# Start-up order of the one-hot look-ups, per-table ready semaphores, and the PE keep-warm filler on the last tile

A Trainium2 kernel in raw Bass, reviewed for correctness before it was run.

## The reference

~~~python
import numpy as np
import jax
import jax.numpy as jnp
def _softmax(x, axis=-1):
    return jax.nn.softmax(x, axis=axis)
def _gelu(x):
    return jax.nn.gelu(x, approximate=True)
def _silu(x):
    return jax.nn.silu(x)
def _sigmoid(x):
    return jax.nn.sigmoid(x)
def _layernorm(x, axis=-1, eps=1e-05):
    m = jnp.mean(x, axis=axis, keepdims=True)
    v = jnp.var(x, axis=axis, keepdims=True)
    return (x - m) / jnp.sqrt(v + eps)
def _scatter_add(tgt, idx, src, axis=0):
    return tgt.at[idx].add(src)
def _segment_sum(src, seg, n):
    return jax.ops.segment_sum(src, seg, n)
kernel_name = 'mk_dlrm_tower_d1_rec_r8_ae8f63'
def setup_inputs(seed: int=0):
    np.random.seed(seed)
    _w = jnp.asarray
    def _rec_inputs():
        import jax
        import jax.numpy as jnp
        _tk = jax.random.key(seed)
        dense_ctx = jax.random.normal(jax.random.fold_in(_tk, 190), (512, 16), jnp.float32)
        ids = jnp.stack([jax.random.randint(jax.random.fold_in(_tk, 200 + f), (512,), 0, v, jnp.int32) for f, v in enumerate([1000, 125000, 12500, 1000, 12500, 1250, 1000, 12500, 1250, 1000, 1250, 1250, 12500, 12500, 1000, 12500, 1250, 1000, 1250, 12500, 1000, 1000, 12500, 1000, 1000, 1000, 1000])], axis=1)
        tbl_0 = 0.05 * jax.random.normal(jax.random.fold_in(_tk, 500 + 0), (1000, 128), jnp.float32)
        tbl_1 = 0.05 * jax.random.normal(jax.random.fold_in(_tk, 500 + 1), (125000, 128), jnp.float32)
        tbl_2 = 0.05 * jax.random.normal(jax.random.fold_in(_tk, 500 + 2), (12500, 128), jnp.float32)
        tbl_3 = 0.05 * jax.random.normal(jax.random.fold_in(_tk, 500 + 3), (1000, 128), jnp.float32)
        tbl_4 = 0.05 * jax.random.normal(jax.random.fold_in(_tk, 500 + 4), (12500, 128), jnp.float32)
        tbl_5 = 0.05 * jax.random.normal(jax.random.fold_in(_tk, 500 + 5), (1250, 128), jnp.float32)
        tbl_6 = 0.05 * jax.random.normal(jax.random.fold_in(_tk, 500 + 6), (1000, 128), jnp.float32)
        tbl_7 = 0.05 * jax.random.normal(jax.random.fold_in(_tk, 500 + 7), (12500, 128), jnp.float32)
        tbl_8 = 0.05 * jax.random.normal(jax.random.fold_in(_tk, 500 + 8), (1250, 128), jnp.float32)
        tbl_9 = 0.05 * jax.random.normal(jax.random.fold_in(_tk, 500 + 9), (1000, 128), jnp.float32)
        tbl_10 = 0.05 * jax.random.normal(jax.random.fold_in(_tk, 500 + 10), (1250, 128), jnp.float32)
        tbl_11 = 0.05 * jax.random.normal(jax.random.fold_in(_tk, 500 + 11), (1250, 128), jnp.float32)
        tbl_12 = 0.05 * jax.random.normal(jax.random.fold_in(_tk, 500 + 12), (12500, 128), jnp.float32)
        tbl_13 = 0.05 * jax.random.normal(jax.random.fold_in(_tk, 500 + 13), (12500, 128), jnp.float32)
        tbl_14 = 0.05 * jax.random.normal(jax.random.fold_in(_tk, 500 + 14), (1000, 128), jnp.float32)
        tbl_15 = 0.05 * jax.random.normal(jax.random.fold_in(_tk, 500 + 15), (12500, 128), jnp.float32)
        tbl_16 = 0.05 * jax.random.normal(jax.random.fold_in(_tk, 500 + 16), (1250, 128), jnp.float32)
        tbl_17 = 0.05 * jax.random.normal(jax.random.fold_in(_tk, 500 + 17), (1000, 128), jnp.float32)
        tbl_18 = 0.05 * jax.random.normal(jax.random.fold_in(_tk, 500 + 18), (1250, 128), jnp.float32)
        tbl_19 = 0.05 * jax.random.normal(jax.random.fold_in(_tk, 500 + 19), (12500, 128), jnp.float32)
        tbl_20 = 0.05 * jax.random.normal(jax.random.fold_in(_tk, 500 + 20), (1000, 128), jnp.float32)
        tbl_21 = 0.05 * jax.random.normal(jax.random.fold_in(_tk, 500 + 21), (1000, 128), jnp.float32)
        tbl_22 = 0.05 * jax.random.normal(jax.random.fold_in(_tk, 500 + 22), (12500, 128), jnp.float32)
        tbl_23 = 0.05 * jax.random.normal(jax.random.fold_in(_tk, 500 + 23), (1000, 128), jnp.float32)
        tbl_24 = 0.05 * jax.random.normal(jax.random.fold_in(_tk, 500 + 24), (1000, 128), jnp.float32)
        tbl_25 = 0.05 * jax.random.normal(jax.random.fold_in(_tk, 500 + 25), (1000, 128), jnp.float32)
        tbl_26 = 0.05 * jax.random.normal(jax.random.fold_in(_tk, 500 + 26), (1000, 128), jnp.float32)
        _rk = jax.random.fold_in(_tk, 7)
        W_top1 = 0.0521996 * jax.random.normal(jax.random.fold_in(_tk, 801), (367, 512), jnp.float32)
        W_top2 = 0.0441942 * jax.random.normal(jax.random.fold_in(_tk, 802), (512, 256), jnp.float32)
        W_top3 = 0.0625 * jax.random.normal(jax.random.fold_in(_tk, 803), (256, 1), jnp.float32)
        b_top1 = jnp.zeros((512,), jnp.float32)
        b_top2 = jnp.zeros((256,), jnp.float32)
        return (dense_ctx, ids, tbl_0, tbl_1, tbl_2, tbl_3, tbl_4, tbl_5, tbl_6, tbl_7, tbl_8, tbl_9, tbl_10, tbl_11, tbl_12, tbl_13, tbl_14, tbl_15, tbl_16, tbl_17, tbl_18, tbl_19, tbl_20, tbl_21, tbl_22, tbl_23, tbl_24, tbl_25, tbl_26, W_top1, b_top1, W_top2, b_top2, W_top3)
    dense_ctx, ids, tbl_0, tbl_1, tbl_2, tbl_3, tbl_4, tbl_5, tbl_6, tbl_7, tbl_8, tbl_9, tbl_10, tbl_11, tbl_12, tbl_13, tbl_14, tbl_15, tbl_16, tbl_17, tbl_18, tbl_19, tbl_20, tbl_21, tbl_22, tbl_23, tbl_24, tbl_25, tbl_26, W_top1, b_top1, W_top2, b_top2, W_top3 = _rec_inputs()
    def _L0_rec_setup():
        import jax, jax.numpy as jnp
        import numpy as np
        B, F, D = (2048, 27, 128)
        _TRIL_I, _TRIL_J = np.tril_indices(F, k=-1)
        key = jax.random.key(seed)
        features = jax.random.normal(key, (B, F, D), dtype=jnp.float32)
        return {'features': features}
    _L0_rec_all = _L0_rec_setup()
    _L0_rec_in = {k: v for k, v in _L0_rec_all.items() if k in ()}
    del _L0_rec_all
    return {'dense_ctx': dense_ctx, 'ids': ids, 'tbl_0': tbl_0, 'tbl_1': tbl_1, 'tbl_2': tbl_2, 'tbl_3': tbl_3, 'tbl_4': tbl_4, 'tbl_5': tbl_5, 'tbl_6': tbl_6, 'tbl_7': tbl_7, 'tbl_8': tbl_8, 'tbl_9': tbl_9, 'tbl_10': tbl_10, 'tbl_11': tbl_11, 'tbl_12': tbl_12, 'tbl_13': tbl_13, 'tbl_14': tbl_14, 'tbl_15': tbl_15, 'tbl_16': tbl_16, 'tbl_17': tbl_17, 'tbl_18': tbl_18, 'tbl_19': tbl_19, 'tbl_20': tbl_20, 'tbl_21': tbl_21, 'tbl_22': tbl_22, 'tbl_23': tbl_23, 'tbl_24': tbl_24, 'tbl_25': tbl_25, 'tbl_26': tbl_26, 'W_top1': W_top1, 'b_top1': b_top1, 'W_top2': W_top2, 'b_top2': b_top2, 'W_top3': W_top3}
def reference(dense_ctx, ids, tbl_0, tbl_1, tbl_2, tbl_3, tbl_4, tbl_5, tbl_6, tbl_7, tbl_8, tbl_9, tbl_10, tbl_11, tbl_12, tbl_13, tbl_14, tbl_15, tbl_16, tbl_17, tbl_18, tbl_19, tbl_20, tbl_21, tbl_22, tbl_23, tbl_24, tbl_25, tbl_26, W_top1, b_top1, W_top2, b_top2, W_top3):
    import jax
    import jax.numpy as jnp
    def _L0_rec_ref(features):
        import jax, jax.numpy as jnp
        import numpy as np
        B, F, D = (2048, 27, 128)
        _TRIL_I, _TRIL_J = np.tril_indices(F, k=-1)
        xactions = jnp.einsum('bfd,bgd->bfg', features, features)
        activations = xactions[:, _TRIL_I, _TRIL_J]
        return activations
    e = jnp.stack([tbl_0[ids[:, 0]], tbl_1[ids[:, 1]], tbl_2[ids[:, 2]], tbl_3[ids[:, 3]], tbl_4[ids[:, 4]], tbl_5[ids[:, 5]], tbl_6[ids[:, 6]], tbl_7[ids[:, 7]], tbl_8[ids[:, 8]], tbl_9[ids[:, 9]], tbl_10[ids[:, 10]], tbl_11[ids[:, 11]], tbl_12[ids[:, 12]], tbl_13[ids[:, 13]], tbl_14[ids[:, 14]], tbl_15[ids[:, 15]], tbl_16[ids[:, 16]], tbl_17[ids[:, 17]], tbl_18[ids[:, 18]], tbl_19[ids[:, 19]], tbl_20[ids[:, 20]], tbl_21[ids[:, 21]], tbl_22[ids[:, 22]], tbl_23[ids[:, 23]], tbl_24[ids[:, 24]], tbl_25[ids[:, 25]], tbl_26[ids[:, 26]]], axis=1)
    z = _L0_rec_ref(e)
    z = z.reshape(z.shape[0], -1)
    h = jnp.concatenate([z, dense_ctx], axis=1)
    h = jnp.maximum(h @ W_top1 + b_top1, 0.0)
    h = jnp.maximum(h @ W_top2 + b_top2, 0.0)
    y = h @ W_top3
    return y
_drawn_inputs = setup_inputs
def setup_inputs(seed=0):
    import zlib
    import numpy as np
    out = dict(_drawn_inputs(seed))
    spreads = {'b_top1': (0.0, 0.1), 'b_top2': (0.0, 0.1)}
    factors = {}
    for name, (base, spread) in spreads.items():
        noise = np.random.default_rng([zlib.crc32(name.encode()), seed]).standard_normal(out[name].shape)
        drawn = base * np.exp(spread * noise) if base else spread * noise
        out[name] = jnp.asarray(drawn.astype(out[name].dtype))
    for name, factor in factors.items():
        out[name] = (out[name] * factor).astype(out[name].dtype)
    return out
~~~

## The kernel before

This version passed the check below.

~~~python
from contextlib import ExitStack
import concourse.bass as bass
from concourse import mybir
F32 = mybir.dt.float32
F16 = mybir.dt.float16
BF16 = mybir.dt.bfloat16
I32 = mybir.dt.int32
U32 = mybir.dt.uint32
ALU = mybir.AluOpType
ACT = mybir.ActivationFunctionType
P = 128
DMA = 16
FEATURES = 27
GROUP = 4
LOOKED_UP = [range(0, 9, 3), range(14, 20, 3)]
GATHERED = [range(1, 13, 3), range(2, 14, 3), range(9, 21, 3), range(13, 25, 3), range(23, 27), range(20, 22)]
FIRST = ["u0", "u1", "u2", "g0", "u3", "g1", "u4", "g2", "g3", "u5", "g4", "u6"]
LAST_LOOK_UP = 3
KEEP_WARM = 12
SIDE = FEATURES - 1
PER_BANK = 16
CHUNKS = 8
def pair_of(i):
    return i * (i - 1) // 2
def span(group):
    return slice(group[0], group[-1] + 1, group.step)
def build(nc, dense_ctx, ids, tables, W_top1, b_top1, W_top2, b_top2, W_top3, y):
    batch, n_dense = dense_ctx.shape
    d = tables[0].shape[1]
    n_in, n_h1 = W_top1.shape
    n_h2 = W_top2.shape[1]
    pairs = pair_of(FEATURES)
    tiles = batch // P
    k1 = [(k, min(P, n_in - k)) for k in range(0, n_in, P)]
    m1, m2 = n_h1 // P, n_h2 // P
    half1 = m1 // 2
    zt_cut = len(k1) - 1
    k_last = k1[-1][1]
    rounds = P // PER_BANK
    half_rounds = rounds // 2
    assert m2 == 2 and d == P and n_in == pairs + n_dense
    looked_groups = [*LOOKED_UP, GATHERED[-1]]
    looked = [f for group in looked_groups for f in group]
    gathered = [f for group in GATHERED for f in group]
    n_look = len(looked) - len(GATHERED[-1])
    assert sorted(looked[:n_look] + gathered) == list(range(FEATURES))
    rows = tables[looked[0]].shape[0]
    assert all(tables[f].shape[0] == rows for f in looked) and rows % CHUNKS == 0 and rows <= 2048
    V = rows // CHUNKS
    V16 = V // 16 * 16
    dve_banks = (len(GATHERED) + 1) // 2
    act_banks = len(GATHERED) // 2
    n_tables = len(looked)
    last_group = len(GATHERED) - 1
    group_of = [g for g, group in enumerate(looked_groups) for _ in group]
    place_of = [n for group in looked_groups for n in range(len(group))]
    with ExitStack() as ctx:
        def sb(name, shape, dt=F32):
            return ctx.enter_context(nc.sbuf_tensor(name, shape, dt))
        def ps(name, shape):
            return ctx.enter_context(nc.psum_tensor(name, shape, F32))
        def sem(name):
            return ctx.enter_context(nc.semaphore(name))
        ident = sb("ident", [P, P])
        ident16 = sb("ident16", [P, P], F16)
        vocab_col = sb("vocab_col", [V, CHUNKS], I32)
        vocab = sb("vocab", [V, CHUNKS, P], F16)
        ids_all = sb("ids_all", [P, tiles, FEATURES], I32)
        ids16 = sb("ids16", [P, n_tables, tiles], F16)
        ids_row = sb("ids_row", [V, n_tables, batch], F16)
        onehot = sb("onehot", [V, n_tables, CHUNKS, P], BF16)
        tbl = sb("tbl", [V, n_tables, CHUNKS, d])
        rest = sb("rest", [V, n_tables, CHUNKS, d])
        third = sb("third", [V, n_tables, CHUNKS, d], BF16)
        X = sb("X", [P, 2, len(gathered), d])
        ET = sb("ET", [P, P, FEATURES])
        G = sb("G", [SIDE, SIDE, P])
        Z = sb("Z", [P, n_in])
        ZT = sb("ZT", [P, len(k1), P])
        h1T = sb("h1T", [P, m1, P])
        h2T = sb("h2T", [P, m2, P])
        w1 = sb("w1", [P, len(k1), n_h1])
        w2 = sb("w2", [P, m1, n_h2])
        w3 = sb("w3", [P, m2])
        b1 = sb("b1", [P, m1])
        b2 = sb("b2", [P, m2])
        y_sb = sb("y_sb", [P, tiles])
        ps_x = [ps(f"ps_x{i}", [P, GROUP, P]) for i in range(2)]
        ps_l = [ps(f"ps_l{i}", [P, GROUP, P]) for i in range(2)]
        ps_g = [ps(f"ps_g{i}", [P, GROUP, P]) for i in range(2)]
        ps_m = [ps(f"ps_m{i}", [P, GROUP, P]) for i in range(2)]
        ps_z = ps_m[0][:, :, :].rearrange("p a b -> p (a b)")
        ps_zt = ps_m
        ps_h1 = ps_g
        ps_h2 = ps_m
        ps_y = ps_g[0]
        ps_look = [*ps_l, ps_x[last_group % 2]]
        ps_ids = [*ps_x, *ps_l, *ps_g, ps_m[0]]
        def high(x):
            return x.bitcast(BF16)[:, 1::2]
        ident_zero, ident_ready, ident16_ready = sem("ident_zero"), sem("ident_ready"), sem("ident16_ready")
        numbered, vocab_ready = sem("numbered"), sem("vocab_ready")
        ids_in, ids16_ready = sem("ids_in"), sem("ids16_ready")
        ids_spread = sem("ids_spread")
        row_ready = sem("row_ready")
        tbl_in = [sem(f"tbl_in{k}") for k in range(n_tables)]
        rest_ready, third_ready = sem("rest_ready"), sem("third_ready")
        onehot_ready = sem("onehot_ready")
        looked_up = [sem(f"looked_up{k}") for k in range(n_look)]
        x_in = [[sem(f"x_in{b}{g}") for g in range(len(GATHERED))] for b in range(2)]
        dense_in, w1_in, w2_in, small_in = sem("dense_in"), sem("w1_in"), sem("w2_in"), sem("small_in")
        turned = [sem(f"turned{g}") for g in range(len(GATHERED))]
        et_x = [sem("et_x_dve"), sem("et_x_act")]
        et_l = [sem("et_l_dve"), sem("et_l_act")]
        dots = sem("dots")
        g_dve, g_act = sem("g_dve"), sem("g_act")
        z_laid = sem("z_laid")
        z_kept = sem("z_kept")
        z_turned = sem("z_turned")
        zt_dve, zt_act = sem("zt_dve"), sem("zt_act")
        h1_done = sem("h1_done")
        h1_dve, h1_act = sem("h1_dve"), sem("h1_act")
        h2_done = sem("h2_done")
        h2_dve, h2_act = sem("h2_dve"), sem("h2_act")
        y_done, y_kept, y_out = sem("y_done"), sem("y_kept"), sem("y_out")
        dense_tiles = dense_ctx.rearrange("(p t) c -> t p c", t=tiles)
        block = ctx.enter_context(nc.Block())
        @block.sync
        def _(sp):
            sp.dma_start(ids_all[:, :, :], ids.rearrange("(p t) f -> p t f", t=tiles)).then_inc(ids_in, DMA)
            for k, f in enumerate(looked):
                table = tables[f].rearrange("(v c) d -> v (c d)", c=CHUNKS)
                to = tbl[:, k, :, :].rearrange("v c d -> v (c d)")
                sp.dma_start(to[0:V16, :], table[0:V16, :]).then_inc(tbl_in[k], DMA)
                sp.dma_start(to[V16:V, :], table[V16:V, :]).then_inc(tbl_in[k], DMA)
            sp.dma_start(Z[:, pairs:n_in], dense_tiles[0, :, :]).then_inc(dense_in, DMA)
            for c, (k, kn) in enumerate(k1):
                sp.dma_start(w1[0:kn, c, :], W_top1[k:k + kn, :]).then_inc(w1_in, DMA)
            sp.dma_start(w2[:, :, :], W_top2.rearrange("(c p) n -> p c n", p=P)).then_inc(w2_in, DMA)
            with sp.Fori(1, tiles) as t:
                sp.wait_ge(z_turned, t)
                sp.dma_start(Z[:, pairs:n_in], dense_tiles[t, :, :]).then_inc(dense_in, DMA)
            sp.wait_ge(y_kept, tiles)
            sp.dma_start(y.rearrange("(p t) o -> p (t o)", t=tiles), y_sb[:, :]).then_inc(y_out, DMA)
            sp.wait_ge(y_out, DMA)
        @block.gpsimd
        def _(pool):
            pool.memset(ident[:, :], 0.0).then_inc(ident_zero, 1)
            pool.iota(vocab_col[:, :], pattern=[[1, CHUNKS]], base=0, channel_multiplier=CHUNKS).then_inc(numbered, 1)
            pool.wait_ge(ident_zero, 1)
            pool.affine_select(out=ident[:, :], in_=ident[:, :], compare_op=ALU.not_equal, fill=1.0,
                               base=0, pattern=[[-1, P]], channel_multiplier=1).then_inc(ident_ready, 1)
            pool.wait_ge(ids_in, DMA)
            for t in range(tiles):
                q = 0
                for g, group in enumerate(GATHERED if t else GATHERED[:-1]):
                    if t >= 2:
                        pool.wait_ge(turned[g], t - 1)
                    for f in group:
                        pool.indirect_dma_start(
                            out=X[:, t % 2, q, :], out_offset=None, in_=tables[f][:, :],
                            in_offset=bass.IndirectOffsetOnAxis(ap=ids_all[:, t, f:f + 1].bitcast(U32), axis=0),
                        ).then_inc(x_in[t % 2][g], DMA)
                        q += 1
        @block.tensor
        def _(pe):
            def look_up(k, half, t):
                g, n = group_of[k], place_of[k]
                if half == 0:
                    if n == 0 and t:
                        pe.wait_ge(et_l[g], t)
                    if k == n_look:
                        pe.wait_ge(et_x[last_group % 2], last_group // 2)
                    if t == 0:
                        pe.wait_ge(third_ready, k + 1)
                    pe.wait_ge(onehot_ready, (n_tables + (t - 1) * n_look if t else 0) + k + 1)
                for c in range(half * CHUNKS // 2, (half + 1) * CHUNKS // 2):
                    for part, values in enumerate((high(tbl[:, k, c, :]), high(rest[:, k, c, :]), third[:, k, c, :])):
                        last = pe.matmul(ps_look[g][:, n, :], values, onehot[:, k, c, :],
                                         start=(c == 0 and part == 0), stop=(c == CHUNKS - 1 and part == 2))
                if half and k < n_look:
                    last.then_inc(looked_up[k], 1)
                elif half and k == n_tables - 1:
                    last.then_inc(turned[last_group], 1)
            def turn(g, t):
                group = GATHERED[g]
                q = sum(len(x) for x in GATHERED[:g])
                loads = t // 2 + 1 if t % 2 or g < last_group else t // 2
                pe.wait_ge(x_in[t % 2][g], loads * DMA * len(group))
                before = t * (dve_banks, act_banks)[g % 2] + g // 2
                if before:
                    pe.wait_ge(et_x[g % 2], before)
                for n in range(len(group)):
                    last = pe.transpose(ps_x[g % 2][:, n, :], X[:, t % 2, q + n, :], ident[:, :])
                last.then_inc(turned[g], 1)
            def products(t):
                todo = [(k, half) for k in range(n_look) for half in range(2)] if t + 1 < tiles else []
                def look_up_next():
                    if todo:
                        look_up(*todo.pop(0), t + 1)
                    elif t + 1 == tiles:
                        for _ in range(KEEP_WARM):
                            pe.matmul(ps_l[0][:, 0, :], ident16[:, :], ident16[:, :], start=True, stop=True)
                if todo:
                    look_up_next()
                pe.wait_ge(et_x[0], (t + 1) * dve_banks)
                pe.wait_ge(et_x[1], (t + 1) * act_banks)
                pe.wait_ge(et_l[0], t + 1)
                pe.wait_ge(et_l[1], t + 1)
                if t:
                    pe.wait_ge(y_kept, t)
                for r in range(rounds):
                    if r >= 2:
                        pe.wait_ge((g_dve, g_act)[r % 2], t * half_rounds + r // 2)
                    bank = ps_g[r % 2][:, :, :].rearrange("p a b -> p (a b)")
                    for n in range(PER_BANK):
                        p = r * PER_BANK + n
                        last = pe.matmul(bank[0:SIDE, n * SIDE:(n + 1) * SIDE], ET[:, p, 0:SIDE],
                                         ET[:, p, 1:FEATURES], start=True, stop=True)
                    last.then_inc(dots, 1)
                look_up_next()
                pe.wait_ge(g_dve, (t + 1) * half_rounds)
                pe.wait_ge(g_act, (t + 1) * half_rounds)
                for i in range(1, FEATURES):
                    last = pe.transpose(ps_z[:, pair_of(i):pair_of(i + 1)], G[0:i, i - 1, :], ident[0:i, 0:i])
                last.then_inc(z_laid, 1)
                look_up_next()
                pe.wait_ge(z_kept, t + 1)
                pe.wait_ge(dense_in, (t + 1) * DMA)
                for c, (k, kn) in enumerate(k1):
                    bank, slot = (ps_zt[0], c) if c < zt_cut else (ps_zt[1], 0)
                    last = pe.transpose(bank[0:kn, slot, :], Z[:, k:k + kn], ident[:, :])
                last.then_inc(z_turned, 1)
                look_up_next()
                pe.wait_ge(zt_dve, t + 1)
                pe.wait_ge(zt_act, t + 1)
                for m in range(m1):
                    for c, (k, kn) in enumerate(k1):
                        last = pe.matmul(ps_h1[1 - m // half1][:, m % half1, :], w1[0:kn, c, m * P:(m + 1) * P],
                                         ZT[0:kn, c, :], start=(c == 0), stop=(c == len(k1) - 1))
                    if m % half1 == half1 - 1:
                        last.then_inc(h1_done, 1)
                look_up_next()
                for half in range(2):
                    if half == 0:
                        pe.wait_ge(h1_act, (t + 1) * half1)
                    else:
                        pe.wait_ge(h1_dve, (t + 1) * half1)
                    for m in range(m2):
                        for c in range(half * half1, (half + 1) * half1):
                            last = pe.matmul(ps_h2[1 - m][:, 0, :], w2[:, c, m * P:(m + 1) * P], h1T[:, c, :],
                                             start=(c == 0), stop=(c == m1 - 1))
                        if half:
                            last.then_inc(h2_done, 1)
                look_up_next()
                pe.wait_ge(h2_act, t + 1)
                pe.wait_ge(h2_dve, t + 1)
                for c in range(m2):
                    last = pe.matmul(ps_y[:, 0, 0:1], h2T[:, c, :], w3[:, c:c + 1],
                                     start=(c == 0), stop=(c == m2 - 1))
                last.then_inc(y_done, 1)
                look_up_next()
                return todo
            pe.wait_ge(ident16_ready, 1)
            pe.wait_ge(ids16_ready, len(looked_groups))
            for k in range(n_tables):
                for t in range(tiles):
                    last = pe.matmul(ps_ids[k][0:V, t, :], ids16[:, k, t:t + 1].to_broadcast([P, V]), ident16[:, :],
                                     start=True, stop=True)
                last.then_inc(ids_spread, 1)
            pe.wait_ge(row_ready, n_tables)
            pe.wait_ge(ident_ready, 1)
            for step in FIRST:
                if step[0] == "u":
                    look_up(int(step[1:]), 0, 0)
                    look_up(int(step[1:]), 1, 0)
                else:
                    turn(int(step[1:]), 0)
            pe.wait_ge(w1_in, len(k1) * DMA)
            pe.wait_ge(w2_in, DMA)
            pe.wait_ge(small_in, 3 * DMA)
            left = products(0)
            for t in range(1, tiles):
                for g in range(len(GATHERED)):
                    turn(g, t)
                    share = -(-len(left) // (LAST_LOOK_UP - g + 1)) if 1 <= g <= LAST_LOOK_UP else 0
                    for _ in range(share):
                        look_up(*left.pop(0), t)
                left = products(t)
        def et_part(group, bank):
            return ET[:, :, span(group)].rearrange("d p f -> d f p"), bank[:, 0:len(group), :]
        def g_round(r):
            to = G[:, :, r * PER_BANK:(r + 1) * PER_BANK].rearrange("j i p -> j p i")
            bank = ps_g[r % 2][:, :, :].rearrange("p a b -> p (a b)")
            return to, bank[0:SIDE, 0:PER_BANK * SIDE].rearrange("j (p i) -> j p i", i=SIDE)
        @block.vector
        def _(dve):
            def make_onehot(k, t):
                shape = [V, CHUNKS, P]
                mine = ids_row[:, k, bass.ds(t * P, P)].unsqueeze(1).to_broadcast(shape)
                dve.tensor_tensor(onehot[:, k, :, :], mine, vocab[:, :, :], ALU.is_equal).then_inc(onehot_ready, 1)
            def cut(k):
                def flat(x):
                    return x[:, k, :, :].rearrange("v c d -> v (c d)")
                dve.wait_ge(tbl_in[k], 2 * DMA)
                dve.tensor_tensor(flat(rest), flat(tbl), high(flat(tbl)), ALU.subtract).then_inc(rest_ready, 1)
                dve.wait_ge(rest_ready, k + 1)
                dve.tensor_tensor(flat(third), flat(rest), high(flat(rest)), ALU.subtract).then_inc(third_ready, 1)
            def keep_looked_up(t):
                dve.wait_ge(looked_up[len(LOOKED_UP[0]) - 1], t + 1)
                dve.tensor_copy(*et_part(LOOKED_UP[0], ps_l[0])).then_inc(et_l[0], 1)
            def keep_gathered(g, t):
                dve.wait_ge(turned[g], t + 1)
                dve.tensor_copy(*et_part(GATHERED[g], ps_x[0])).then_inc(et_x[0], 1)
            def make_next_first(t):
                dve.wait_ge(looked_up[0], t + 1)
                make_onehot(0, t + 1)
            def products(t, more):
                for r in range(0, rounds, 2):
                    dve.wait_ge(dots, t * rounds + (r + 1))
                    dve.tensor_copy(*g_round(r)).then_inc(g_dve, 1)
                    if more:
                        for k in range(1 + (n_look - 1) * (r // 2) // half_rounds,
                                       1 + (n_look - 1) * (r // 2 + 1) // half_rounds):
                            dve.wait_ge(looked_up[k], t + 1)
                            make_onehot(k, t + 1)
                dve.wait_ge(z_laid, t + 1)
                dve.tensor_copy(Z[:, 0:pairs], ps_z[:, 0:pairs]).then_inc(z_kept, 1)
                dve.wait_ge(z_turned, t + 1)
                dve.tensor_copy(ZT[:, 0:zt_cut, :], ps_zt[0][:, 0:zt_cut, :]).then_inc(zt_dve, 1)
                dve.wait_ge(h1_done, t * 2 + 2)
                for m in range(half1, m1):
                    dve.tensor_scalar(h1T[:, m, :], ps_h1[0][:, m - half1, :], b1[:, m:m + 1], 0.0, ALU.add, ALU.max) \
                       .then_inc(h1_dve, 1)
                dve.wait_ge(h2_done, t * m2 + 2)
                dve.tensor_scalar(h2T[:, 1, :], ps_h2[0][:, 0, :], b2[:, 1:2], 0.0, ALU.add, ALU.max) \
                   .then_inc(h2_dve, 1)
                if more:
                    keep_looked_up(t + 1)
                dve.wait_ge(y_done, t + 1)
                dve.tensor_copy(y_sb[:, bass.ds(t, 1)], ps_y[:, 0, 0:1]).then_inc(y_kept, 1)
            dve.wait_ge(ids_in, DMA)
            k = 0
            for group in looked_groups:
                dve.tensor_copy(ids16[:, k:k + len(group), :],
                                ids_all[:, :, span(group)].rearrange("p t f -> p f t")).then_inc(ids16_ready, 1)
                k += len(group)
            dve.wait_ge(ident_ready, 1)
            dve.tensor_copy(ident16[:, :], ident[:, :]).then_inc(ident16_ready, 1)
            dve.wait_ge(vocab_ready, 1)
            for k in range(n_tables):
                cut(k)
                dve.wait_ge(row_ready, k + 1)
                make_onehot(k, 0)
            make_next_first(0)
            dve.wait_ge(small_in, 3 * DMA)
            products(0, True)
            with dve.Fori(1, tiles - 1) as t:
                keep_gathered(0, t)
                make_next_first(t)
                for g in range(2, len(GATHERED), 2):
                    keep_gathered(g, t)
                products(t, True)
            for g in range(0, len(GATHERED), 2):
                keep_gathered(g, tiles - 1)
            products(tiles - 1, False)
        @block.scalar
        def _(act):
            def keep_looked_up(g, t):
                act.wait_ge(looked_up[len(LOOKED_UP[0]) - 1 if g == 0 else n_look - 1], t + 1)
                act.copy(*et_part(LOOKED_UP[g], ps_l[g])).then_inc(et_l[g], 1)
            def keep_gathered(g, t):
                act.wait_ge(turned[g], t + 1)
                act.copy(*et_part(GATHERED[g], ps_x[g % 2])).then_inc(et_x[g % 2], 1)
            def products(t):
                for r in range(1, rounds, 2):
                    act.wait_ge(dots, t * rounds + (r + 1))
                    act.copy(*g_round(r)).then_inc(g_act, 1)
                act.wait_ge(z_turned, t + 1)
                act.copy(ZT[0:k_last, zt_cut, :], ps_zt[1][0:k_last, 0, :]).then_inc(zt_act, 1)
                act.wait_ge(h1_done, t * 2 + 1)
                for m in range(half1):
                    act.activation(h1T[:, m, :], ps_h1[1][:, m, :], ACT.Relu, bias=b1[:, m:m + 1]).then_inc(h1_act, 1)
                act.wait_ge(h2_done, t * m2 + 1)
                act.activation(h2T[:, 0, :], ps_h2[1][:, 0, :], ACT.Relu, bias=b2[:, 0:1]).then_inc(h2_act, 1)
            act.wait_ge(numbered, 1)
            act.copy(vocab[:, :, :], vocab_col[:, :].unsqueeze(2).to_broadcast([V, CHUNKS, P])).then_inc(vocab_ready, 1)
            for k in range(n_tables):
                act.wait_ge(ids_spread, k + 1)
                act.copy(ids_row[:, k, :].rearrange("v (t p) -> v t p", p=P), ps_ids[k][0:V, :, :]) \
                   .then_inc(row_ready, 1)
            with nc.allow_non_contiguous_dma(reason="biases and W_top3, one value per partition"):
                act.dma_start(b1[:, :], b_top1.rearrange("(m p) -> p m", p=P)).then_inc(small_in, DMA)
                act.dma_start(b2[:, :], b_top2.rearrange("(m p) -> p m", p=P)).then_inc(small_in, DMA)
                act.dma_start(w3[:, :], W_top3.rearrange("(m p) o -> p (m o)", p=P)).then_inc(small_in, DMA)
            for step in FIRST:
                n = int(step[1:])
                if step[0] == "g":
                    keep_gathered(n, 0)
                elif n == n_tables - 1:
                    keep_gathered(last_group, 0)
                elif n < n_look and place_of[n] == len(LOOKED_UP[group_of[n]]) - 1:
                    keep_looked_up(group_of[n], 0)
            act.wait_ge(small_in, 3 * DMA)
            products(0)
            with act.Fori(1, tiles) as t:
                for g in range(1, len(GATHERED), 2):
                    keep_gathered(g, t)
                    if g == LAST_LOOK_UP:
                        keep_looked_up(1, t)
                products(t)
def kernel(**inputs):
    import numpy as np
    import concourse.bacc as bacc
    from concourse import mybir
    from concourse.bass_utils import run_bass_kernel_spmd
    nc = bacc.Bacc("TRN2", target_bir_lowering=False, num_devices=1)
    arrays, aps = {}, {}
    for name, value in inputs.items():
        value = np.ascontiguousarray(value)
        arrays[f"in_{name}"] = value
        aps[name] = nc.dram_tensor(f"in_{name}", value.shape, mybir.dt.from_np(value.dtype),
                                   kind="ExternalInput").ap()
    batch = inputs["ids"].shape[0]
    y = nc.dram_tensor("out_y", (batch, 1), mybir.dt.float32, kind="ExternalOutput").ap()
    tables = [aps[f"tbl_{f}"] for f in range(FEATURES)]
    build(nc, aps["dense_ctx"], aps["ids"], tables, aps["W_top1"], aps["b_top1"], aps["W_top2"], aps["b_top2"],
          aps["W_top3"], y)
    result = run_bass_kernel_spmd(nc, [arrays], core_ids=[0])
    return result.results[0]["out_y"]
~~~

## The change

The change moves table 0's look-up for tile 1 into the start-up sequence, as step "n0" between the last gathered group and look-up u6, so that PE has work while the last table is being cut. The shared one-hot counter becomes one semaphore per table, so a wait depends only on that table's tile number and not on the global order of one-hot builds. The keep-warm matmuls of the last tile are confined to the three long PE waits and shortened to ten each. Vector and PE now walk the same `FIRST` list.

~~~diff
--- before.py
+++ after.py
@@ -13,11 +13,11 @@
 FEATURES = 27
 GROUP = 4
 LOOKED_UP = [range(0, 9, 3), range(14, 20, 3)]
 GATHERED = [range(1, 13, 3), range(2, 14, 3), range(9, 21, 3), range(13, 25, 3), range(23, 27), range(20, 22)]
-FIRST = ["u0", "u1", "u2", "g0", "u3", "g1", "u4", "g2", "g3", "u5", "g4", "u6"]
+FIRST = ["u0", "u1", "u2", "g0", "u3", "g1", "u4", "g2", "g3", "u5", "g4", "n0", "u6"]
 LAST_LOOK_UP = 3
-KEEP_WARM = 12
+KEEP_WARM = 10
 SIDE = FEATURES - 1
 PER_BANK = 16
 CHUNKS = 8
 def pair_of(i):
@@ -104,9 +104,9 @@
         ids_spread = sem("ids_spread")
         row_ready = sem("row_ready")
         tbl_in = [sem(f"tbl_in{k}") for k in range(n_tables)]
         rest_ready, third_ready = sem("rest_ready"), sem("third_ready")
-        onehot_ready = sem("onehot_ready")
+        onehot_ready = [sem(f"onehot_ready{k}") for k in range(n_tables)]
         looked_up = [sem(f"looked_up{k}") for k in range(n_look)]
         x_in = [[sem(f"x_in{b}{g}") for g in range(len(GATHERED))] for b in range(2)]
         dense_in, w1_in, w2_in, small_in = sem("dense_in"), sem("w1_in"), sem("w2_in"), sem("small_in")
         turned = [sem(f"turned{g}") for g in range(len(GATHERED))]
@@ -172,9 +172,9 @@
                     if k == n_look:
                         pe.wait_ge(et_x[last_group % 2], last_group // 2)
                     if t == 0:
                         pe.wait_ge(third_ready, k + 1)
-                    pe.wait_ge(onehot_ready, (n_tables + (t - 1) * n_look if t else 0) + k + 1)
+                    pe.wait_ge(onehot_ready[k], t + 1)
                 for c in range(half * CHUNKS // 2, (half + 1) * CHUNKS // 2):
                     for part, values in enumerate((high(tbl[:, k, c, :]), high(rest[:, k, c, :]), third[:, k, c, :])):
                         last = pe.matmul(ps_look[g][:, n, :], values, onehot[:, k, c, :],
                                          start=(c == 0 and part == 0), stop=(c == CHUNKS - 1 and part == 2))
@@ -193,16 +193,19 @@
                 for n in range(len(group)):
                     last = pe.transpose(ps_x[g % 2][:, n, :], X[:, t % 2, q + n, :], ident[:, :])
                 last.then_inc(turned[g], 1)
             def products(t):
-                todo = [(k, half) for k in range(n_look) for half in range(2)] if t + 1 < tiles else []
+                ahead = sum(step[0] == "n" for step in FIRST) if t == 0 else 0
+                todo = [(k, half) for k in range(ahead, n_look) for half in range(2)] if t + 1 < tiles else []
                 def look_up_next():
                     if todo:
                         look_up(*todo.pop(0), t + 1)
-                    elif t + 1 == tiles:
+                def fill_wait():
+                    look_up_next()
+                    if t + 1 == tiles:
                         for _ in range(KEEP_WARM):
                             pe.matmul(ps_l[0][:, 0, :], ident16[:, :], ident16[:, :], start=True, stop=True)
-                if todo:
+                if not ahead:
                     look_up_next()
                 pe.wait_ge(et_x[0], (t + 1) * dve_banks)
                 pe.wait_ge(et_x[1], (t + 1) * act_banks)
                 pe.wait_ge(et_l[0], t + 1)
@@ -217,22 +220,22 @@
                         p = r * PER_BANK + n
                         last = pe.matmul(bank[0:SIDE, n * SIDE:(n + 1) * SIDE], ET[:, p, 0:SIDE],
                                          ET[:, p, 1:FEATURES], start=True, stop=True)
                     last.then_inc(dots, 1)
-                look_up_next()
+                fill_wait()
                 pe.wait_ge(g_dve, (t + 1) * half_rounds)
                 pe.wait_ge(g_act, (t + 1) * half_rounds)
                 for i in range(1, FEATURES):
                     last = pe.transpose(ps_z[:, pair_of(i):pair_of(i + 1)], G[0:i, i - 1, :], ident[0:i, 0:i])
                 last.then_inc(z_laid, 1)
-                look_up_next()
+                fill_wait()
                 pe.wait_ge(z_kept, t + 1)
                 pe.wait_ge(dense_in, (t + 1) * DMA)
                 for c, (k, kn) in enumerate(k1):
                     bank, slot = (ps_zt[0], c) if c < zt_cut else (ps_zt[1], 0)
                     last = pe.transpose(bank[0:kn, slot, :], Z[:, k:k + kn], ident[:, :])
                 last.then_inc(z_turned, 1)
-                look_up_next()
+                fill_wait()
                 pe.wait_ge(zt_dve, t + 1)
                 pe.wait_ge(zt_act, t + 1)
                 for m in range(m1):
                     for c, (k, kn) in enumerate(k1):
@@ -273,8 +276,11 @@
             for step in FIRST:
                 if step[0] == "u":
                     look_up(int(step[1:]), 0, 0)
                     look_up(int(step[1:]), 1, 0)
+                elif step[0] == "n":
+                    look_up(int(step[1:]), 0, 1)
+                    look_up(int(step[1:]), 1, 1)
                 else:
                     turn(int(step[1:]), 0)
             pe.wait_ge(w1_in, len(k1) * DMA)
             pe.wait_ge(w2_in, DMA)
@@ -297,9 +303,9 @@
         def _(dve):
             def make_onehot(k, t):
                 shape = [V, CHUNKS, P]
                 mine = ids_row[:, k, bass.ds(t * P, P)].unsqueeze(1).to_broadcast(shape)
-                dve.tensor_tensor(onehot[:, k, :, :], mine, vocab[:, :, :], ALU.is_equal).then_inc(onehot_ready, 1)
+                dve.tensor_tensor(onehot[:, k, :, :], mine, vocab[:, :, :], ALU.is_equal).then_inc(onehot_ready[k], 1)
             def cut(k):
                 def flat(x):
                     return x[:, k, :, :].rearrange("v c d -> v (c d)")
                 dve.wait_ge(tbl_in[k], 2 * DMA)
@@ -347,13 +353,16 @@
                 k += len(group)
             dve.wait_ge(ident_ready, 1)
             dve.tensor_copy(ident16[:, :], ident[:, :]).then_inc(ident16_ready, 1)
             dve.wait_ge(vocab_ready, 1)
-            for k in range(n_tables):
-                cut(k)
-                dve.wait_ge(row_ready, k + 1)
-                make_onehot(k, 0)
-            make_next_first(0)
+            for step in FIRST:
+                k = int(step[1:])
+                if step[0] == "u":
+                    cut(k)
+                    dve.wait_ge(row_ready, k + 1)
+                    make_onehot(k, 0)
+                elif step == "n0":
+                    make_next_first(0)
             dve.wait_ge(small_in, 3 * DMA)
             products(0, True)
             with dve.Fori(1, tiles - 1) as t:
                 keep_gathered(0, t)
~~~

## The check

The check is the build for the chip, then a run in the instruction-level simulator with its race detector on. The run must end, and the outputs must be finite and agree with the reference within bounds. The ways it can end:

A. it passes
B. a data race: two accesses to the same memory (SBUF, PSUM or DRAM) that nothing orders, a PSUM bank conflict among them
C. a semaphore race: a wait that different increments can meet, or an increment or clear that is not ordered with a wait and can change what the wait sees
D. deadlock or hang: instructions wait on each other for ever, whether the build finds the cycle, the simulator stops, or the run times out
E. NaN or inf turns up in an output or on the way
F. wrong values: finite, but they differ from the reference by more than the check allows
G. a read of memory that was never written or still holds another tile's data, or an access out of bounds
H. the build refuses the kernel: no space, an operand or instruction that the hardware rules do not allow, or a check of the builder such as low-precision accumulation
I. the chip stops the program with an error

## The review, before the run

Sizes: tiles = 4, n_look = 5, n_tables = 7, rounds = 8. Tables 0–2 use `ps_l[0]`, tables 3–4 use `ps_l[1]`, and tables 5–6 use `ps_x[1]` at tile 0.

**One-hot semaphores.** `pe.wait_ge(onehot_ready[k], t + 1)` is met only by VectorE increments of that table.
- Table 0 gets one increment at u0, one at "n0", and one from each `make_next_first(t)` at t = 1 and 2. That makes 4.
- Tables 1–4 get one at tile 0 and one in each of products(0..2). The loop gives k = 1, 2, 3, 4 at r = 0, 2, 4, 6, which makes 4.
- Tables 5 and 6 get one each and are waited on once.

No wait can be met by a later increment. Each rebuild first waits on `looked_up[k] >= t + 1`, and PE raises that again only after the next one-hot.

**One-hot reuse at "n0".** VectorE rewrites `onehot[:, 0]` after `looked_up[0] >= 1`. That increment sits on the last tile-0 matmul of table 0, so PE has finished reading. `ids_row` for table 0 was already waited for at u0 and covers all tiles.

**PSUM bank `ps_l[0]`.** The early look-up has n = 0 and t = 1, so it waits `et_l[0] >= 1`. ScalarE gives that increment at u2, after copying the bank out. The next reader is VectorE's `keep_looked_up(1)`, which waits `looked_up[2] >= 2`. PE runs in order, so slots 0 and 1 are done by then. `start=True` clears bits for the whole bank, but both halves of table 0 finish before table 1 starts there. u6 continues in `ps_x[1]`, a different bank, and u5's group there is already closed.

**Start-up deadlock.** At "n0" PE needs ScalarE past u2 and VectorE past u5. VectorE's "n0" needs only PE's u0. ScalarE reaches its g4 copy from PE's g4, which precedes "n0". u6's cut follows "n0" on VectorE without needing any later PE step. There is no cycle.

**ScalarE and the new step.** "n0" gives n = 0. It is not "g", not 6, and `place_of[0]` is 0 rather than 2, so no copy is issued. VectorE skips the "g" steps. `cut` still runs in order 0..6, so `rest_ready >= k + 1` and `third_ready >= k + 1` still hold.

**Work list of products(0).** `ahead` = 1 leaves 8 halves. Three `fill_wait` and three `look_up_next` calls take six, and (4,0) and (4,1) remain. At tile 1 the shares are 1, 1 and 0, so both run before turn(3). ScalarE's `keep_looked_up(1, 1)` needs `looked_up[4] >= 2`, which is then available. Half (2,1) now runs after the h1 matmuls. VectorE waits for it only after its h2 step, so that wait is also met.

**Tiles 1 and 2.** `ahead` = 0 and there are ten halves. Seven are taken in products and three after turns 1–3, as before. Each table-0 look-up waits for the VectorE `et_l[0]` increment of the previous tile.

**Last tile.** `todo` is empty, so the first `look_up_next()` does nothing. The fillers write `ps_l[0]` only after `et_l[0] >= 4`: one ScalarE increment plus three from VectorE, the last of which follows the final read. Dropping the filler after h1, h2 and y removes no ordering, because every consumer has its own semaphore wait.

**Other.** The gather counts, `x_in`, `turned`, ET reuse, operand shapes and numerics are unchanged. Six semaphores are added, for a total in the seventies against the 256 on the core, of which some are reserved. Names do not clash.

The place that deserves the least trust is "n0" itself, since it is the one look-up for tile 1 issued before products(0) has waited for the ET copies. Its own two waits, on `et_l[0]` and `onehot_ready[0]`, cover it.

A 93%, B 2%, C 1%, D 2%, E 0.3%, F 0.7%, G 0.3%, H 0.5%, I 0.2%

Forecast: A

## The result

The version passed the check.

## An earlier try

An earlier version of this change deadlocked:

~~~text
DeadlockException: Deadlock detected!
simulate(): machine quiescent with 49 timeline(s) still parked — deadlock:
  core 0 I-1982: parked on SemWait { wait: SyncWait { sync_type: semaphore, id: 156, ant_name: Some("dots"), wait_mode: sem_ge_imm, wait_value: Some(1), wait_reg: None }, receive_overhead_ns: 7 }
  core 0 I-1984: parked on DeviceAcquire { device: Engine { engine: DVE, component: WAIT_STAGE }, role: OTHER, parts: DeviceParts { mask: 65535, mode: 0 } }
  core 0 I-1986: parked on DeviceAcquire { device: Engine { engine: DVE, component: WAIT_STAGE }, role: OTHER, parts: DeviceParts { mask: 65535, mode: 0 } }
  core 0 I-1988: parked on DeviceAcquire { device: Engine { engine: DVE, component: WAIT_STAGE }, role: OTHER, parts: DeviceParts { mask: 65535, mode: 0 } }
  core 0 I-1990: parked on DeviceAcquire { device: Engine { engine: DVE, component: WAIT_STAGE }, role: OTHER, parts: DeviceParts { mask: 65535, mode: 0 } }
  core 0 I-1992: parked on DeviceAcquire { device: Engine { engine: DVE, component: WAIT_STAGE }, role: OTHER, parts: DeviceParts { mask: 65535, mode: 0 } }
[cut]
~~~

From that version to this one:

~~~diff
--- before.py
+++ after.py
@@ -204,7 +204,8 @@
                     if t + 1 == tiles:
                         for _ in range(KEEP_WARM):
                             pe.matmul(ps_l[0][:, 0, :], ident16[:, :], ident16[:, :], start=True, stop=True)
-                look_up_next()
+                if not ahead:
+                    look_up_next()
                 pe.wait_ge(et_x[0], (t + 1) * dve_banks)
                 pe.wait_ge(et_x[1], (t + 1) * act_banks)
                 pe.wait_ge(et_l[0], t + 1)
~~~

## Which parts matter

Each of these was run through the same check:

- the change without its part at lines 221 to 227 (from `look_up_next()`) of the kernel before: passed the check

## Why

**The guard at the head of `products`.** This is the riskiest place, and the earlier try decides it.

In the earlier try, `look_up_next()` ran there unconditionally. With step "n0" in `FIRST`, `ahead` is 1 at tile 0, so the first entry of `todo` is table 1, half 0. PE then waits on `pe.wait_ge(onehot_ready[k], t + 1)` for table 1 to reach 2.

The increment that would meet it is on VectorE, inside its `products(0)` at r = 0. It stands behind `dve.wait_ge(dots, t * rounds + (r + 1))`, which asks for 1. PE's first `last.then_inc(dots, 1)` comes after the look-up in PE's order. So PE waits for a one-hot that VectorE holds behind `dots`, and VectorE waits for `dots`, which PE holds behind the look-up.

The printed report agrees. I-1982 is parked on `dots` with `wait_value: Some(1)`, and the lines after it queue at the DVE wait stage. Only VectorE's r = 0 wait asks for 1; ScalarE starts at r = 1 and asks for 2. PE's own entry is not among the printed lines.

`if not ahead:` removes the call at tile 0 alone. Table 1's first look-up for tile 1 then follows all eight rounds, by which time `dots` has been raised. In the kernel before, the call was safe because it took table 0, whose next one-hot is built by `make_next_first(0)` ahead of any `dots` wait. At tiles 1 and 2 `ahead` is 0 and table 0 is first again; on the last tile `todo` is empty.

**One-hot of table 0 at "n0".** VectorE rewrites `onehot[:, 0]` after `dve.wait_ge(looked_up[0], t + 1)` with t = 0. PE raises `looked_up[0]` on the last matmul of u0, so the old contents have been read. PE reads the new contents after `onehot_ready[0]` reaches 2. Dropping the first wait would let the rewrite meet u0's reads (not run).

**Bank `ps_l[0]`.** The early look-up has n = 0 and t = 1, so `pe.wait_ge(et_l[g], t)` applies. ScalarE gives that increment on its copy at u2. Tables 1 and 2 carry no such wait and rely on PE's order behind table 0.

**Per-table semaphores.** By count, VectorE now builds table 0's second one-hot seventh and u6's eighth. Under the old formula "n0" would wait for 8 and u6 for 7. Since PE meets "n0" first, the data would still be covered, but PE would sit at "n0" until u6's one-hot was built. The split therefore buys overlap here rather than correctness (not run).

**Work left over.** Eight halves remain at tile 0, six are taken in `products(0)`, and table 4's two run after turns 1 and 2. ScalarE's `keep_looked_up(1, t)` follows its g = 3 copy, so it finds `looked_up[4]` at 2.

**Fillers.** They overwrite `ps_l[0]` only on the last tile, after `pe.wait_ge(et_l[0], t + 1)` asks for 4: one ScalarE increment and three from VectorE. The call ahead of that wait is `look_up_next()`, which does nothing when `todo` is empty; a `fill_wait()` there would write the bank before the wait (not run). The version that keeps `look_up_next()` in place of the first two `fill_wait()` calls also passed, so the check does not need the fillers at those two places.

**Unsettled.** No run shows the speed gain, nor whether ten filler matmuls do their job.

## On a chip

The simulator pass does not show whether three bursts of ten fillers keep the PE clock up on the last tile. The TensorE page of the Trainium skill says the clock drops back after an idle window of about 3.4 µs, that the window runs freely, and that the point where the clock rises varies from run to run. That the fillers serve this purpose rests on the name `KEEP_WARM` in the code; no timing is shown.

## The review in hindsight

The forecast was right. The deciding steps were the start-up ordering ("There is no cycle") and the count of the work list, "Three `fill_wait` and three `look_up_next` calls take six", which is correct only because the head call is skipped at tile 0.

There is a real flaw. The review used that skip without saying why it must be there, and it named "n0" as the place of least trust. The earlier try shows that the line carrying the load is `if not ahead:`. Reading `todo` with table 0 removed, then finding where VectorE builds table 1's next one-hot (behind its first `dots` wait), would have shown that the unguarded call deadlocks.

The deadlock paragraph covered the start-up sequence only and stopped short of the head of `products(0)`.

## What to carry to other kernels

When work is moved ahead out of a queue, the later calls that pop the queue can shift to different items. For each shifted call, find where the other engine produces the new item and check that this production does not wait on something the caller issues later. The earlier try here deadlocked on one such call, and skipping that call on the one trip where the queue was shortened cured it.
